# A change to a kernel

A Trainium2 kernel in raw Bass. Each change is traced through the code before it is run; then its result is given, and at the end why.

## The inputs

From the reference program:

~~~python
kernel_name = 'mk_xattn_seq_d4_seqx_r8_d3ba6f'
~~~

The reference program's inputs, by name, type and shape:

~~~text
x: float32 [32, 64, 256]
ctx_2048: float32 [32, 64, 256]
mask_1x1xSxS2_fc1: float32 [1, 1, 64, 64]
mask_Bx1xSxS2_ff1: float32 [32, 1, 64, 64]
mask_BxS2_bf1: bool [32, 64]
L0_xattn_ln1_s: float32 [256]
L0_xattn_ln1_b: float32 [256]
L0_xattn_w_qkv: float32 [256, 768]
L0_xattn_b_qkv: float32 [768]
L0_xattn_w_ao: float32 [256, 256]
L0_xattn_b_ao: float32 [256]
L0_xattn_ln2_s: float32 [256]
L0_xattn_ln2_b: float32 [256]
L0_xattn_w_q: float32 [256, 256]
L0_xattn_b_q: float32 [256]
L0_xattn_w_kv: float32 [256, 512]
L0_xattn_b_kv: float32 [512]
L0_xattn_w_co: float32 [256, 256]
L0_xattn_b_co: float32 [256]
L0_xattn_ln3_s: float32 [256]
L0_xattn_ln3_b: float32 [256]
L0_xattn_w1: float32 [256, 1024]
L0_xattn_b1: float32 [1024]
L0_xattn_w2: float32 [1024, 256]
L0_xattn_b2: float32 [256]
L1_xattn_ln1_w: float32 [256]
L1_xattn_ln1_b: float32 [256]
L1_xattn_ln2_w: float32 [256]
L1_xattn_ln2_b: float32 [256]
L1_xattn_maa_x: float32 [256]
L1_xattn_maa_w1: float32 [256, 160]
L1_xattn_maa_w2: float32 [5, 32, 256]
L1_xattn_maa_stack: float32 [1, 5, 256]
L1_xattn_time_decay: float32 [256]
L1_xattn_td_w1: float32 [256, 64]
L1_xattn_td_w2: float32 [64, 256]
L1_xattn_u: float32 [32, 8, 1]
L1_xattn_Wr: float32 [256, 256]
L1_xattn_Wk: float32 [256, 256]
L1_xattn_Wv: float32 [256, 256]
L1_xattn_Wg: float32 [256, 256]
L1_xattn_Wo: float32 [256, 256]
L1_xattn_gn_w: float32 [256]
L1_xattn_gn_b: float32 [256]
L1_xattn_ffn_maa_k: float32 [256]
L1_xattn_ffn_maa_r: float32 [256]
L1_xattn_Wfk: float32 [256, 256]
L1_xattn_Wfr: float32 [256, 256]
L1_xattn_Wfv: float32 [256, 256]
L2_xattn_ln1_scale: float32 [256]
L2_xattn_ln1_offset: float32 [256]
L2_xattn_wq1: float32 [256, 2048]
L2_xattn_bq1: float32 [2048]
L2_xattn_wk1: float32 [256, 2048]
L2_xattn_bk1: float32 [2048]
L2_xattn_wv1: float32 [256, 2048]
L2_xattn_bv1: float32 [2048]
L2_xattn_wo1: float32 [2048, 256]
L2_xattn_bo1: float32 [256]
L2_xattn_bias_k1: float32 [1, 1, 16, 128]
L2_xattn_bias_v1: float32 [1, 1, 16, 128]
L2_xattn_ln2_scale: float32 [256]
L2_xattn_ln2_offset: float32 [256]
L2_xattn_wq2: float32 [256, 2048]
L2_xattn_bq2: float32 [2048]
L2_xattn_wk2: float32 [256, 2048]
L2_xattn_bk2: float32 [2048]
L2_xattn_wv2: float32 [256, 2048]
L2_xattn_bv2: float32 [2048]
L2_xattn_wo2: float32 [2048, 256]
L2_xattn_bo2: float32 [256]
L2_xattn_bias_k2: float32 [1, 1, 16, 128]
L2_xattn_bias_v2: float32 [1, 1, 16, 128]
L2_xattn_ln_mlp_scale: float32 [256]
L2_xattn_ln_mlp_offset: float32 [256]
L2_xattn_w_fc1: float32 [256, 1024]
L2_xattn_b_fc1: float32 [1024]
L2_xattn_w_fc2: float32 [1024, 256]
L2_xattn_b_fc2: float32 [256]
L3_xattn_ln1_w: float32 [256]
L3_xattn_ln1_b: float32 [256]
L3_xattn_q_w: float32 [256, 256]
L3_xattn_q_b: float32 [256]
L3_xattn_k_w: float32 [256, 256]
L3_xattn_k_b: float32 [256]
L3_xattn_v_w: float32 [256, 256]
L3_xattn_v_b: float32 [256]
L3_xattn_cproj_w: float32 [256, 256]
L3_xattn_cproj_b: float32 [256]
L3_xattn_ln2_w: float32 [256]
L3_xattn_ln2_b: float32 [256]
L3_xattn_fc_w: float32 [256, 1024]
L3_xattn_fc_b: float32 [1024]
L3_xattn_proj_w: float32 [1024, 256]
L3_xattn_proj_b: float32 [256]
~~~

## The kernel

This version passes the check below. Parts that the changes do not touch are left out, as marked.

~~~python
import numpy as np
import concourse.bass as bass
from concourse import mybir
from contextlib import ExitStack
P = 128
D = 256
KT = D // P
NSEQ, SEQ = 32, 64
CHUNKS = 4
NB = NSEQ // CHUNKS
TOK = NB * SEQ
NT = TOK // P
HF = 4 * D
MT = HF // P
# ... lines 15 to 17 left out
H2 = 16
KX = SEQ + 1
# ... lines 20 to 25 left out
QK_OWN = [(0, True), (0, False), (1, True), (1, False)]
# ... lines 27 to 43 left out
NCOL = _at
ROWS = ["L0_bv_s", "L0_b_ao", "L0_bv_c", "L0_b_co", "L0_b2", "L2_bo1", "L2_bo2", "L2_bf2",
# ... lines 46 to 52 left out
NCONST = _at
WRES = [("L0_qkv", KT * 3 * D), ("L0_ao", KT * D), ("L0_q", KT * D), ("L0_kv", KT * 2 * D), ("L0_co", KT * D),
        ("L1_m1", KT * 160), ("L1_m2a", D), ("L1_m2b", D), ("L1_td1", KT * 64), ("L1_td2", D),
        ("L1_W", 8 * KT * D), ("L3_qkv", 3 * KT * D), ("L3_c", KT * D)]
WAT = {}
_at = 0
for _n, _w in WRES:
    WAT[_n] = (_at, _w)
    _at += _w
NWRES = _at
def build(nc, t_x, t_ctx, t_state, t_ltor, t_cross, t_bmask, t_cols, t_rows, t_consts, t_wres, t_mlp,
# ... lines 64 to 68 left out
    ctx = ExitStack()
    with ctx:
        def sb(name, cols, dt=f32):
            return ctx.enter_context(nc.sbuf_tensor(name, [P, cols], dt))[:, :]
        def view(ap, pat, **kw):
            return ap.rearrange(pat, **kw)
        cols = sb("cols", NCOL)
        rows = view(sb("rows", len(ROWS) * D), "p (r d) -> p r d", d=D)
        consts = sb("consts", NCONST)
        wres = sb("wres", NWRES)
        mlp_w = sb("mlp_w", KT * HF + MT * D)
        X = view(sb("X", NT * D), "p (t d) -> p t d", d=D)
        xn = view(sb("xn", NT * D), "p (t d) -> p t d", d=D)
        gn = xn.rearrange("p t d -> p (t d)").rearrange("p (c n) -> p c n", c=KT)
        ctxT = view(sb("ctxT", KT * TOK), "p (k n) -> p k n", k=KT)
        hT = view(sb("hT", KT * TOK), "p (k n) -> p k n", k=KT)
# ... lines 85 to 89 left out
        w2ring = view(sb("w2ring", 3 * 3 * KT * P), "p (s w) -> p s w", s=3)
        b2ring = view(sb("b2ring", 3 * 2 * P), "p (s w d) -> p s w d", s=3, w=2)
        dbv = view(sb("dbv", 2 * P), "p (s d) -> p s d", s=2)
        m_self = sb("m_self", SEQ)
        m_cross = view(sb("m_cross", NT * SEQ), "p (t k) -> p t k", t=NT)
        m_key8 = view(sb("m_key8", NT * SEQ, mybir.dt.uint8), "p (t k) -> p t k", t=NT)
# ... lines 96 to 99 left out
        s0 = view(sb("s0", KT * NB * S8), "p (k b j) -> p k b j", k=KT, b=NB)
        bst = view(sb("bst", NT * 6), "p (t s) -> p t s", t=NT)
        mv = view(sb("mv", NT * 2), "p (t s) -> p t s", t=NT)
        rstd = sb("rstd", NT)
# ... lines 104 to 112 left out
        def carve(layer, n):
            at = used.get(layer, 0)
            used[layer] = at + n
            assert used[layer] <= ARENA, (layer, used[layer])
            return arena[:, at:at + n]
        kbd = view(carve("att", KT * HG * TOK), "p (g h n) -> p g h n", g=KT, h=HG)
        T = view(carve("att", TR * TOK), "p (s h k) -> p s h k", s=TR, h=HG)
# ... lines 120 to 125 stand in the diff
        zA = carve("l1", TOK)
        zB = carve("l1", TOK)
        tw = carve("l1", TOK)
# ... lines 129 to 137 left out
        q2 = view(carve("l2", 2 * TOK), "p (s n) -> p s n", s=2)
# ... lines 139 to 142 left out
        c2T = view(carve("l2", H2 * TOK), "p (h n) -> p h n", h=H2)
        wo2 = view(carve("l2", H2 * D), "p (h d) -> p h d", h=H2)
        bank = [ctx.enter_context(nc.psum_tensor(f"bank{i}", [P, 512], f32)) for i in range(8)]
        RING = 6
        def col(name, k=0):
            return cols[:, COL[name] + k:COL[name] + k + 1]
        def row(name):
            return rows[:, ROWS.index(name), :]
# ... lines 151 to 156 left out
        ident = const("ident")
        sel = view(const("sel"), "p (j c) -> p j c", j=S8)
        hmask = const("headmask")
        w1 = view(mlp_w[:, 0:KT * HF], "p (k n) -> p k n", k=KT)
        w2 = view(mlp_w[:, KT * HF:], "p (m n) -> p m n", m=MT)
# ... lines 162 to 169 stand in the diff
            qk_mm qk_T kbd_dve kbd_pool v_mm v_bd att_scores att_scaled att_masked att_max att_sub att_exp
            att_tp att_PT att_pv att_out proj_mm
            mlp_up_mm mlp_act
# ... lines 173 to 175 left out
            l2_dbv l2_q_mm l2_q l2_k_mm l2_k l2_kb l2_v_mm l2_v l2_scores l2_max l2_sub l2_exp l2_prob_a
            l2_prob_b l2_rden l2_tp l2_PT l2_pv l2_c""".split()
        loop_sems = [sem(n) for n in names]
# ... lines 179 to 201 stand in the diff
                def take(pe, tag, stage, n):
                    i = ring["n"] % RING
                    ring["n"] += 1
                    if ring["freed"][i]:
                        pe.wait_ge(S[ring["freed"][i][0]], ring["freed"][i][1])
                    ring["freed"][i] = (stage, n)
                    ring["at"][tag] = i
                    return bank[i]
                def held(tag):
                    return bank[ring["at"][tag]]
# ... lines 212 to 227 stand in the diff
                            last = mm(b[0:rows_out, :], w[:, k, m0:m0 + rows_out], src[:, k, :],
                                      start=(k == 0), stop=(k == w.shape[1] - 1))
                        last.then_inc(S[signal], 1)
                    def out_proj(site, w, src, nk, before):
                        for t in range(NT):
                            before(t)
                            b = take(pe, ("proj", site, t), "x_updated", NT * site + t + 1)
                            for k in range(nk):
# ... lines 236 to 267 stand in the diff
                            if s < U:
                                g, t, n = s // NT, s % NT, U * a + s
                                if s == 0:
                                    pe.wait_ge(S["qk_T"], 4 * a + (2 if own else 3))
                                    pe.wait_ge(S["kbd_dve"], HG * (a + 1))
                                if s == NT:
                                    pe.wait_ge(S["qk_T"], 4 * a + 4)
                                    pe.wait_ge(S["kbd_pool"], HG * (a + 1))
# ... lines 276 to 282 stand in the diff
                                    last = mm(b[h * SEQ:(h + 1) * SEQ, :], qT[:, g, q0:q0 + SEQ], kbd[:, g, :, q0:q0 + SEQ],
                                              start=True, stop=True)
                                last.then_inc(S["att_scores"], 1)
                            if LAG <= s < U + LAG:
# ... lines 287 to 289 left out
                                for h in range(4):
                                    last = nc.tensor.transpose(b[:, h * P:(h + 1) * P],
                                                               T[:, n % TR, 2 * h:2 * h + 2, :].rearrange("p h k -> p (h k)"), ident)
                                last.then_inc(S["att_tp"], 1)
                            if s >= LAG + 1:
# ... lines 295 to 300 left out
                                for h in range(4):
                                    o = slice(32 * h, 32 * h + 32)
                                    for half in range(2):
                                        mm(b[o, half * SEQ:(half + 1) * SEQ], vbd[:, 2 * t + half, 4 * g + h, :],
                                           PTs[:, n % 2, h, half * SEQ:(half + 1) * SEQ], start=True, stop=True,
                                           tile_position=(0, 32 * h))
# ... lines 307 to 331 stand in the diff
                    m1 = weight("L1_m1")
                    pe.wait_ge(S["l1_xm0"], KT)
# ... lines 334 to 392 left out
                    for c in range(KT):
                        pe.wait_ge(S["l1_gn"], c + 1)
                        b = take(pe, ("gn", c), "l1_gn_T", c + 1)
                        for t in range(NT):
                            last = nc.tensor.transpose(b[:, t * P:(t + 1) * P], gn[:, c, t * P:(t + 1) * P], ident)
# ... lines 398 to 405 left out
                    for t in range(NT):
                        b = take(pe, ("rr", t), "l1_rr", t + 1)
                        for k in range(KT):
                            last = mm(b[:, 0:D], xm[:, 1, k, t * P:(t + 1) * P], l1w[:, 6, k, :], start=(k == 0), stop=(k == KT - 1))
                        last.then_inc(S["l1_rr_mm"], 1)
                    pe.wait_ge(S["l1_kk"], KT)
                    out_proj(4, l1w[:, 7], aT, KT, lambda t: None)
                    def cross2(z, L, site):
                        def head_w(n):
# ... lines 415 to 420 stand in the diff
                            w = head_w(n)
                            pe.wait_ge(S[f"w2_in{n % 3}"], 32 * (n // 3 + 1))
                            linear(("k2", n), w[:, 1], ctxT, 0, "l2_k_mm", "l2_k", n + 1)
                            b = take(pe, ("v2", n), "l2_v", n + 1)
                            for t in range(NT):
                                for k in range(KT):
                                    last = mm(b[:, t * P:(t + 1) * P], ctxT[:, k, t * P:(t + 1) * P], w[:, 2, k, :],
                                              start=(k == 0), stop=(k == KT - 1))
                            last.then_inc(S["l2_v_mm"], 1)
                        def scores(h):
                            n = H2 * z + h
                            pe.wait_ge(S["l2_q"], n + 1)
                            pe.wait_ge(S["l2_k"], n + 1)
                            pe.wait_ge(S["l2_kb"], n + 1)
                            b = take(pe, ("s2", n), "l2_sub", n + 1)
                            for t in range(NT):
                                for half in range(2):
                                    q0 = t * P + half * SEQ
                                    last = mm(b[half * SEQ:(half + 1) * SEQ, t * KX:(t + 1) * KX], q2[:, n % 2, q0:q0 + SEQ],
                                              k2[:, n % 2, 2 * t + half, :], start=True, stop=True)
                            last.then_inc(S["l2_scores"], 1)
                        def turn(h):
                            n = H2 * z + h
                            pe.wait_ge(S["l2_prob_a"], n + 1)
                            pe.wait_ge(S["l2_prob_b"], n + 1)
                            b = take(pe, ("tp2", n), "l2_PT", n + 1)
                            for t in range(NT):
                                last = nc.tensor.transpose(b[:, t * P:(t + 1) * P], pbd[:, n % 2, t, :], ident)
                            last.then_inc(S["l2_tp"], 1)
                        def weigh(h):
                            n = H2 * z + h
                            pe.wait_ge(S["l2_PT"], n + 1)
                            pe.wait_ge(S["l2_v"], n + 1)
                            b = take(pe, ("pv2", n), "l2_c", n + 1)
# ... lines 455 to 493 stand in the diff
                            if n == (0 if own else KT):
                                norm(L, ln_s, ln_b)
                            act.wait_ge(S["qk_mm"], 4 * a + n + 1)
                            out, b = (kT, bk) if key else (qT, bq)
                            A(out[:, m, :], held(("qk", a, n))[:, :], ACT.Identity, bias=col(b, m)).then_inc(S["qk_T"], 1)
# ... lines 499 to 510 left out
                    def mlp(m, bias, func):
# ... lines 512 to 535 left out
                    for c in range(KT):
                        act.wait_ge(S["l1_dec_mm"], c + 1)
                        A(dtmp[:, c, :], held(("dec", c))[:, :], ACT.Exp, bias=col("L1_time_decay", c)).then_inc(S["l1_dec"], 1)
                        act.wait_ge(S["l1_dec"], 2 * c + 1)
                        A(wdec[:, c, :].rearrange("p (b s) -> p b s", s=SLOT)[:, :, 1:SLOT],
                          dtmp[:, c, :].rearrange("p (b s) -> p b s", s=SEQ), ACT.Exp, scale=-1.0).then_inc(S["l1_dec"], 1)
# ... lines 542 to 548 stand in the diff
                        act.wait_ge(S["l1_var"], c + 1)
                        A(gn_sd, gn_var, ACT.Sqrt).then_inc(S["l1_sd"], 1)
# ... lines 551 to 568 left out
                    def cross2(z, L, bq, bk, ln_s, ln_b):
                        def query(h):
                            n = H2 * z + h
                            act.wait_ge(S["l2_q_mm"], n + 1)
                            if n >= 2:
                                act.wait_ge(S["l2_scores"], n - 1)
                            A(q2[:, n % 2, :], held(("q2", n))[:, :], ACT.Identity, bias=col(bq, h)).then_inc(S["l2_q"], 1)
                        def keys(h):
                            n = H2 * z + h
                            act.wait_ge(S["l2_k_mm"], n + 1)
                            if n == 0:
                                act.wait_ge(S["x_updated"], 5 * NT)
                            if n >= 2:
                                act.wait_ge(S["l2_scores"], n - 1)
                            A(k2[:, n % 2, :, 0:SEQ], held(("k2", n))[:, :].rearrange("p (b k) -> p b k", b=NB), ACT.Identity,
                              bias=col(bk, h)).then_inc(S["l2_k"], 1)
# ... lines 585 to 597 stand in the diff
                            A(PT2[:, n % 2].rearrange("p t q -> p (t q)"), held(("tp2", n))[:, :], ACT.Copy).then_inc(S["l2_PT"], 1)
                    cross2(0, 5, "L2_bq1", "L2_bk1", "L2_ln1_s", "L2_ln1_b")
# ... lines 600 to 606 left out
                def _(dve):
                    V = nc.vector
                    steps = [0]
                    def settle(ins):
                        steps[0] += 1
# ... lines 612 to 617 stand in the diff
                                dve.wait_ge(S["proj_mm"], NT * site + t + 1)
                                y = held(("proj", site, t))[:, 0:D]
# ... lines 620 to 624 left out
                                if biased is not None:
                                    dve.wait_ge(S["x_biased"], biased + 1)
                                V.tensor_tensor(X[:, t, :], X[:, t, :], y, ALU.add).then_inc(S["x_updated"], 1)
                            if 1 <= s <= NT and L is not None:
# ... lines 629 to 641 stand in the diff
                        for h in range(HG):
                            V.tensor_scalar(kbd[:, 0, h, :], kT[:, 0, :], hmask[:, h:h + 1], None, ALU.mult).then_inc(S["kbd_dve"], 1)
                        def values():
                            for g in range(NT // 2):
                                dve.wait_ge(S["v_mm"], 2 * a + g + 1)
                                for half in range(2):
                                    for par in range(2):
                                        src = held(("v", a, g))[half * SEQ:(half + 1) * SEQ, :].rearrange(
                                            "p (t h r d) -> p t h r d", t=2, h=8, r=2)[:, :, :, par, :]
                                        brow = row(bv)[half * SEQ:(half + 1) * SEQ, :].rearrange(
                                            "p (h r d) -> p h r d", h=8, r=2)[:, :, par, :].unsqueeze(1).to_broadcast([SEQ, 2, 8, 16])
                                        dst = vbd[par * SEQ:(par + 1) * SEQ, 4 * g + half:4 * g + half + 3:2, :, par * 16:(par + 1) * 16]
                                        V.tensor_tensor(dst, src, brow, ALU.add).then_inc(S["v_bd"], 1)
# ... lines 655 to 657 left out
                        for s in range(U + LAG + 1):
# ... lines 659 to 674 left out
                            if s >= LAG + 1:
# ... lines 676 to 678 left out
                                b = held(("pv", n))
                                settle(V.reciprocal(rden[:, n % 2, :], b[:, P:2 * P]))
# ... lines 681 to 687 stand in the diff
                    attention(1, "L0_bv_c", lambda t: m_cross[:, t, :])
# ... lines 689 to 695 stand in the diff
                        V.tensor_tensor(o[:, :, 1:SEQ], h[:, :, 0:SEQ - 1], h[:, :, 1:SEQ], ALU.subtract)
                        settle(V.tensor_tensor(o[:, :, 0:1], st, h[:, :, 0:1], ALU.subtract))
                    dve.wait_ge(S["ctxT_ready"], KT)
                    shift(3, 1)
# ... lines 700 to 706 stand in the diff
                        for c in range(KT):
                            dve.wait_ge(S["l1_y_mm"], KT * i + c + 1)
# ... lines 709 to 762 left out
                    for c in range(KT):
                        dve.wait_ge(S["l1_gn_T"], c + 1)
                        dve.wait_ge(S["l1_rkvg"], 4 * KT)
                        V.tensor_tensor(aT[:, c, :], dtmp[:, c, :], gateT[:, c, :], ALU.mult).then_inc(S["l1_gated"], 1)
                    renew(3, None, 4)
                    shift(4, 0)
                    for k, name in enumerate(("L1_fmk", "L1_fmr")):
# ... lines 770 to 776 stand in the diff
                        dve.wait_ge(S["l1_relu"], c + 1)
                        V.tensor_tensor(aT[:, c, :], dtmp[:, c, :], dtmp[:, c, :], ALU.mult).then_inc(S["l1_kk"], 1)
                    renew(4, None, 5, gate=True)
                    def cross2(z, biv):
                        def value(h):
                            n = H2 * z + h
                            dve.wait_ge(S["l2_v_mm"], n + 1)
# ... lines 784 to 828 left out
                def _(pool):
                    G = nc.gpsimd
                    steps = [0]
                    def settle(ins):
                        steps[0] += 1
                        ins.then_inc(S["pool_step"], 1)
                        pool.wait_ge(S["pool_step"], steps[0])
                    def power(out, var, n, signal):
                        settle(G.tensor_scalar(out, var, 1.0, EPS, ALU.mult, ALU.add))
                        G.tensor_tensor(out, out, neghalf.to_broadcast([P, n]), ALU.pow).then_inc(S[signal], 1)
                    def norm(L):
                        for t in range(NT):
                            pool.wait_ge(S["ln_mv"], NT * L + t + 1)
                            if L:
                                pool.wait_ge(S["ln_xn"], NT * (L - 1) + t + 1)
# ... lines 844 to 850 stand in the diff
                        pool.wait_ge(S["qk_T"], 4 * a + (3 if a == 0 else 2))
                        for h in range(HG):
                            G.tensor_scalar(kbd[:, 1, h, :], kT[:, 1, :], hmask[:, h:h + 1], 1.0, ALU.mult, ALU.mult).then_inc(S["kbd_pool"], 1)
                        U = KT * NT
                        for s in range(U + 1):
# ... lines 856 to 860 left out
                            if s >= 1:
                                n = U * a + s - 1
                                pool.wait_ge(S["att_max"], n + 1)
                                G.tensor_tensor(T[:, n % TR], T[:, n % TR], nmax[:, n % TR, :].unsqueeze(2).to_broadcast([P, HG, SEQ]), ALU.add)\
                                    .then_inc(S["att_sub"], 1)
                    pool.wait_ge(s_small, SMALL)
# ... lines 867 to 873 stand in the diff
                    G.tensor_scalar(a_key, m_key, -1.0, NEG_BIG, ALU.add, ALU.mult).then_inc(S["masks_ready"], 1)
                    pool.wait_ge(S["masks_ready"], 3)
# ... lines 876 to 879 left out
                    norm(2)
                    bias(2, "L0_b2")
# ... lines 882 to 888 stand in the diff
                            G.tensor_tensor(o[:, :, 1:SEQ], h[:, :, 0:SEQ - 1], h[:, :, 1:SEQ], ALU.subtract).then_inc(S[signal], 1)
                            G.tensor_tensor(o[:, :, 0:1], st, h[:, :, 0:1], ALU.subtract).then_inc(S[signal], 1)
                    pool.wait_ge(S["ctxT_ready"], KT)
                    pool.wait_ge(S["x_updated"], 3 * NT)
                    G.memset(wdec.rearrange("p k (b s) -> p (k b) s", s=SLOT)[:, :, 0:1], 0.0).then_inc(S["slots_zero"], 1)
# ... lines 894 to 918 left out
                            G.tensor_tensor(dbv[:, n % 2, :], b2ring[:, n % 3, 0, :], b2ring[:, n % 3, 1, :], ALU.subtract).then_inc(S["l2_dbv"], 1)
# ... lines 920 to 942 left out
                    attention(2, lambda t: a_key[:, t, :])
                    norm(9)
# ... lines 945 to 963 stand in the diff
                            .then_inc(S[f"w2_in{n % 3}"], 16)
                    for n in range(3):
                        head_weights(n)
                    sp.wait_ge(S["x_updated"], 3 * NT)
                    sp.dma_start(mlp_w, t_mlp[1]).then_inc(S["mlp_in"], 16)
                    sp.wait_ge(S["x_updated"], 5 * NT)
                    sp.dma_start(flat(wo2), t_wo2[0]).then_inc(S["wo_in"], 16)
                    for n in range(3, 2 * H2):
                        if n == H2 + 3:
                            sp.wait_ge(S["x_updated"], 6 * NT)
                            sp.dma_start(flat(wo2), t_wo2[1]).then_inc(S["wo_in"], 16)
# ... lines 975 to 983 stand in the diff
    p = np.arange(P)
    sel = np.zeros((P, S8, P), np.float32)
# ... lines 986 to 995 left out
    return np.concatenate([parts[n].astype(np.float32) for n, _ in CONSTS], axis=1)
def kernel(**inputs):
# ... lines 998 to 1037 left out
    cols = np.concatenate([vec[n].reshape(-1, P).T for n in COL2 + COL8 + COL16], axis=1)
    rows = np.concatenate([vec[n].reshape(-1) for n in ROWS])
    m2 = L(1, "maa_w2")
    wres = {
# ... lines 1042 to 1050 left out
    wres = np.concatenate([wres[n] for n, _ in WRES], axis=1)
    mlp = np.stack([np.concatenate([rows_on_partitions(a), rows_on_partitions(b)], axis=1) for a, b in
                    ((L(0, "w1"), L(0, "w2")), (L(2, "w_fc1"), L(2, "w_fc2")), (L(3, "fc_w"), L(3, "proj_w")))])
    w2, b2, wo2 = [], [], []
# ... lines 1055 to 1059 left out
    arrays = {
        "x_in": tokens(x), "ctx_in": tokens(enc), "state": st,
        "ltor": g("mask_1x1xSxS2_fc1").reshape(SEQ, SEQ), "cross": tokens(g("mask_Bx1xSxS2_ff1").reshape(NSEQ, SEQ, SEQ)),
        "bmask": g("mask_BxS2_bf1").view(np.uint8).reshape(CHUNKS, NT, 2, SEQ).transpose(0, 2, 1, 3).reshape(CHUNKS, 2, NT * SEQ),
# ... lines 1064 to 1069 stand in the diff
    out = nc.dram_tensor("out_0", (CHUNKS, P, NT * D), mybir.dt.float32, kind="ExternalOutput").ap()
    build(nc, *args, out)
    r = run(nc, [{f"in_{k}": v for k, v in arrays.items()}], core_ids=[0]).results[0]["out_0"]
    return r.reshape(CHUNKS, P, NT, D).transpose(0, 2, 1, 3).reshape(NSEQ, SEQ, D)
~~~

## The check

Each version is built for the chip and then run in the instruction-level simulator with its race detector on. The run must end, and the outputs must be finite and agree with the reference within bounds. A version can fail by a data race, a semaphore race, a deadlock, NaN or inf, wrong values, a read of memory that it has not written, or a refusal by the build. The simulator fills memory that was never written with NaN and refuses most reads of bytes that still belong to an earlier tile.

## Change 1, to the kernel above

~~~diff
--- before.py
+++ after.py
@@ -120,6 +120,7 @@
         PTs = view(carve("att", 2 * TOK), "p (s h q) -> p s h q", s=2, h=4)
         rden = view(carve("att", 2 * P), "p (s q) -> p s q", s=2)
         ctx_tok = view(carve("att", NT * D), "p (t d) -> p t d", t=NT)
+        x_first = view(carve("att", NT * D), "p (t d) -> p t d", t=NT)
         gT = view(carve("mlp", MT * TOK), "p (m n) -> p m n", m=MT)
         sxT = view(carve("l1", KT * TOK), "p (k n) -> p k n", k=KT)
         xm = view(carve("l1", 2 * KT * TOK), "p (s k n) -> p s k n", s=2, k=KT)
@@ -162,8 +163,9 @@
         l1w = view(weight("L1_W", 1)[:, 0, :], "p (w k n) -> p w k n", w=8, k=KT)
         def sem(name):
             return ctx.enter_context(nc.semaphore(name))
-        s_small, s_wl0, s_wl1, s_wl3, s_once = map(sem, ("vectors_in", "w_l0_in", "w_l1_in", "w_l3_in", "preset"))
-        names = """x_in ctx_in state_in mask_in mlp_in wo_in w2_in0 w2_in1 w2_in2 out_done
+        s_small, s_qkv, s_wl0, s_wl1, s_wl3, s_once, s_ctx0, s_chunk0 = map(
+            sem, ("vectors_in", "w_qkv_in", "w_l0_in", "w_l1_in", "w_l3_in", "preset", "ctx0_in", "chunk0_in"))
+        names = """next_in mlp_in wo_in w2_in0 w2_in1 w2_in2 out_done
             masks_ready slots_zero ctx_tp ctxT_ready
             dve_step pool_step act_step
             ln_mv ln_rstd ln_xn ln_tp ln_hT x_biased x_updated
@@ -179,23 +181,42 @@
         S = dict(zip(names, loop_sems))
         nums = [s.num for s in loop_sems]
         assert nums == list(range(nums[0], nums[0] + len(nums)))
+        def flat(ap):
+            return ap.rearrange("p a b -> p (a b)")
+        def load_chunk(queue, c, first, rest):
+            queue.dma_start(flat(ctx_tok), c(t_ctx)).then_inc(first, 16)
+            queue.dma_start(flat(x_first), c(t_x)).then_inc(rest, 16)
+            queue.dma_start(flat(m_cross), c(t_cross)).then_inc(rest, 16)
+            for half in range(2):
+                queue.dma_start(flat(m_key8[half * SEQ:(half + 1) * SEQ]),
+                                c(t_bmask)[half, :].partition_broadcast(SEQ)).then_inc(rest, 16)
+            queue.dma_start(s0.rearrange("p k b j -> p (k b j)"), c(t_state)).then_inc(rest, 16)
+        def load_weights(queue, s, first, last):
+            a, b = WAT[first][0], WAT[last][0] + WAT[last][1]
+            queue.dma_start(wres[:, a:b], t_wres[:, a:b]).then_inc(s, 16)
         with nc.Block() as block:
             @block.sync
             def _(sp):
-                sp.dma_start(consts, t_consts).then_inc(s_small, 16)
-                sp.dma_start(cols, t_cols).then_inc(s_small, 16)
-                sp.dma_start(m_self[0:SEQ, :], t_ltor).then_inc(s_small, 16)
-                sp.dma_start(m_self[SEQ:P, :], t_ltor).then_inc(s_small, 16)
-                sp.dma_start(rows.rearrange("p r d -> p (r d)"), t_rows.partition_broadcast(P)).then_inc(s_small, 16)
-                for s, first, last in ((s_wl0, "L0_qkv", "L0_co"), (s_wl1, "L1_m1", "L1_W"), (s_wl3, "L3_qkv", "L3_c")):
-                    a, b = WAT[first][0], WAT[last][0] + WAT[last][1]
-                    sp.dma_start(wres[:, a:b], t_wres[:, a:b]).then_inc(s, 16)
+                sp.dma_start(consts[:, 0:P], t_consts[:, 0:P]).then_inc(s_small, 16)
+                load_chunk(sp, lambda t: t[0], s_ctx0, s_chunk0)
+                load_weights(sp, s_wl1, "L1_m1", "L1_W")
+            @block.scalar
+            def _(act):
+                act.dma_start(cols, t_cols).then_inc(s_small, 16)
+                load_weights(act, s_qkv, "L0_qkv", "L0_qkv")
+                act.dma_start(m_self[0:SEQ, :], t_ltor).then_inc(s_small, 16)
+                act.dma_start(m_self[SEQ:P, :], t_ltor).then_inc(s_small, 16)
+                act.dma_start(consts[:, P:], t_consts[:, P:]).then_inc(s_small, 16)
+                act.dma_start(rows.rearrange("p r d -> p (r d)"), t_rows.partition_broadcast(P)).then_inc(s_small, 16)
+                load_weights(act, s_wl0, "L0_ao", "L0_co")
+                load_weights(act, s_wl3, "L3_qkv", "L3_c")
             @block.gpsimd
             def _(pool):
                 nc.gpsimd.memset(neghalf, -0.5).then_inc(s_once, 1)
                 nc.gpsimd.memset(vbd, 0.0).then_inc(s_once, 1)
                 nc.gpsimd.memset(pbd, 0.0).then_inc(s_once, 1)
-        SMALL, ONCE = 5 * 16, 3
+        SMALL, ONCE = 6 * 16, 3
+        CHUNK0 = 5 * 16
         with nc.Fori(0, CHUNKS) as chunk:
             with nc.Block() as block:
                 ring = {"n": 0, "freed": [None] * RING, "at": {}}
@@ -212,16 +233,46 @@
                 @block.tensor
                 def _(pe):
                     mm = nc.tensor.matmul
-                    def transposes(tag, src, need, tp, used_by, n_used):
-                        b = [take(pe, (tag, k), used_by, n_used + k + 1) for k in range(KT)]
+                    def transposes():
+                        b = [take(pe, ("ctx", k), "ctxT_ready", k + 1) for k in range(KT)]
                         for t in range(NT):
-                            need(t)
                             for k in range(KT):
-                                last = nc.tensor.transpose(b[k][:, t * P:(t + 1) * P], src[:, t, k * P:(k + 1) * P], ident)
+                                last = nc.tensor.transpose(b[k][:, t * P:(t + 1) * P], ctx_tok[:, t, k * P:(k + 1) * P], ident)
                                 if t == NT - 1:
-                                    last.then_inc(S[tp], 1)
-                    def norm(L):
-                        transposes(("ln", L), xn, lambda t: pe.wait_ge(S["ln_xn"], NT * L + t + 1), "ln_tp", "ln_hT", KT * L)
+                                    last.then_inc(S["ctx_tp"], 1)
+                    def norm(L, before_last=None):
+                        b = [take(pe, ("ln", L, half), "ln_hT", 2 * KT * L + KT * (half + 1)) for half in range(2)]
+                        for t in range(NT):
+                            if t == NT - 1 and before_last:
+                                before_last()
+                            pe.wait_ge(S["ln_xn"], NT * L + t + 1)
+                            for k in range(KT):
+                                o = k * TOK // 2 + t % 2 * P
+                                last = nc.tensor.transpose(b[t // 2][:, o:o + P], xn[:, t, k * P:(k + 1) * P], ident)
+                                if t % 2:
+                                    last.then_inc(S["ln_tp"], 1)
+                    def norm_and_linears(L, jobs):
+                        banks = {}
+                        def half(job, part):
+                            tag, w, m0, signal, used_by, n = job
+                            if part == 0:
+                                banks[tag] = take(pe, tag, used_by, n)
+                            h = slice(part * TOK // 2, (part + 1) * TOK // 2)
+                            for k in range(KT):
+                                last = mm(banks[tag][:, h], w[:, k, m0:m0 + P], hT[:, k, h], start=(k == 0), stop=(k == KT - 1))
+                            if part:
+                                last.then_inc(S[signal], 1)
+                        early = len(jobs) // 2
+                        def before_last():
+                            pe.wait_ge(S["ln_hT"], 2 * KT * L + KT)
+                            for job in jobs[:early]:
+                                half(job, 0)
+                        norm(L, before_last)
+                        for job in jobs[early:]:
+                            half(job, 0)
+                        pe.wait_ge(S["ln_hT"], 2 * KT * (L + 1))
+                        for job in jobs:
+                            half(job, 1)
                     def linear(tag, w, src, m0, signal, used_by, n, rows_out=P):
                         b = take(pe, tag, used_by, n)
                         for k in range(w.shape[1]):
@@ -236,32 +287,28 @@
                                 last = mm(b[:, 0:D], src[:, k, t * P:(t + 1) * P], w[:, k, :],
                                           start=(k == 0), stop=(k == nk - 1))
                             last.then_inc(S["proj_mm"], 1)
-                    def values(a, wv, kv_src):
-                        for g in range(NT // 2):
-                            b = take(pe, ("v", a, g), "v_bd", 8 * a + 4 * (g + 1))
-                            for i in range(2):
-                                t = 2 * g + i
-                                for k in range(KT):
-                                    last = mm(b[:, i * D:(i + 1) * D], kv_src[:, k, t * P:(t + 1) * P], wv[:, k, :],
-                                              start=(k == 0), stop=(k == KT - 1))
-                            last.then_inc(S["v_mm"], 1)
+                    def values(a, wv, kv_src, g):
+                        b = take(pe, ("v", a, g), "v_bd", 8 * a + 4 * (g + 1))
+                        for i in range(2):
+                            t = 2 * g + i
+                            for k in range(KT):
+                                last = mm(b[:, i * D:(i + 1) * D], kv_src[:, k, t * P:(t + 1) * P], wv[:, k, :],
+                                          start=(k == 0), stop=(k == KT - 1))
+                        last.then_inc(S["v_mm"], 1)
                     def attention(a, L, site, wq, wk, wv, kv_src, w_out):
                         def project(m, key, n):
                             w, src = (wk, kv_src) if key else (wq, hT)
                             linear(("qk", a, n), w, src, m * P, "qk_mm", "qk_T", 4 * a + n + 1)
                         own = kv_src is hT
                         if own:
-                            norm(L)
-                            pe.wait_ge(S["ln_hT"], KT * (L + 1))
-                            project(0, True, 0)
-                            project(0, False, 1)
-                            project(1, True, 2)
+                            norm_and_linears(L, [(("qk", a, n), wk if key else wq, m * P, "qk_mm", "qk_T", 4 * a + n + 1)
+                                                 for n, (m, key) in enumerate(QK_OWN[:3])])
                         else:
                             project(0, True, 0)
                             project(1, True, 1)
-                            norm(L)
-                            values(a, wv, kv_src)
-                            pe.wait_ge(S["ln_hT"], KT * (L + 1))
+                            norm(L, lambda: values(a, wv, kv_src, 0))
+                            values(a, wv, kv_src, 1)
+                            pe.wait_ge(S["ln_hT"], 2 * KT * (L + 1))
                             project(0, False, 2)
                         U = KT * NT
                         for s in range(U + LAG + 1):
@@ -276,7 +323,8 @@
                                 if s == 2:
                                     project(1, False, 3)
                                     if own:
-                                        values(a, wv, kv_src)
+                                        for i in range(NT // 2):
+                                            values(a, wv, kv_src, i)
                                 b = take(pe, ("s", n), "att_scaled", n + 1)
                                 for h in range(2):
                                     q0 = t * P + h * SEQ
@@ -307,25 +355,28 @@
                                     last = mm(b[o, P:2 * P], const("ones2"), PTs[:, n % 2, h, :], start=True, stop=True,
                                               tile_position=(0, 32 * h))
                                 last.then_inc(S["att_pv"], 1)
+                        if a == 0:
+                            pe.wait_ge(s_wl0, 16)
                         out_proj(site, w_out, aT, KT, lambda t: pe.wait_ge(S["att_out"], U * a + NT + t + 1))
                     def mlp(m, L, site):
                         pe.wait_ge(S["mlp_in"], 16 * (m + 1))
-                        pe.wait_ge(S["ln_hT"], KT * (L + 1))
-                        for i in range(MT):
+                        norm_and_linears(L, [(("mlp", m, i), w1, i * P, "mlp_up_mm", "mlp_act", MT * m + i + 1)
+                                             for i in range(4)])
+                        for i in range(4, MT):
                             linear(("mlp", m, i), w1, hT, i * P, "mlp_up_mm", "mlp_act", MT * m + i + 1)
                         pe.wait_ge(S["mlp_act"], MT * (m + 1))
                         out_proj(site, w2, gT, MT, lambda t: None)
                     pe.wait_ge(s_small, SMALL)
-                    pe.wait_ge(S["ctx_in"], 16)
-                    transposes("ctx", ctx_tok, lambda t: None, "ctx_tp", "ctxT_ready", 0)
-                    pe.wait_ge(s_wl0, 16)
+                    pe.wait_ge(s_ctx0, 16)
+                    transposes()
+                    pe.wait_ge(s_qkv, 16)
                     pe.wait_ge(s_once, ONCE)
                     qkv = weight("L0_qkv")
                     attention(0, 0, 0, qkv[:, :, 0:D], qkv[:, :, D:2 * D], qkv[:, :, 2 * D:3 * D], hT, weight("L0_ao"))
                     pe.wait_ge(S["ctxT_ready"], KT)
+                    pe.wait_ge(s_wl0, 16)
                     kv = weight("L0_kv")
                     attention(1, 1, 1, weight("L0_q"), kv[:, :, 0:D], kv[:, :, D:2 * D], ctxT, weight("L0_co"))
-                    norm(2)
                     mlp(0, 2, 2)
                     norm(3)
                     pe.wait_ge(s_wl1, 16)
@@ -415,6 +466,7 @@
                             return w2ring[:, n % 3, :].rearrange("p (w k d) -> p w k d", w=3, k=KT)
                         def query(h):
                             n = H2 * z + h
+                            pe.wait_ge(S[f"w2_in{n % 3}"], 32 * (n // 3 + 1))
                             linear(("q2", n), head_w(n)[:, 0], hT, 0, "l2_q_mm", "l2_q", n + 1)
                         def keys_values(h):
                             n = H2 * z + h
@@ -455,39 +507,58 @@
                             for t in range(NT):
                                 last = mm(b[:, t * P:(t + 1) * P], v2[:, n % 2, t, :], PT2[:, n % 2, t, :], start=True, stop=True)
                             last.then_inc(S["l2_pv"], 1)
+                        def project(t, heads):
+                            if heads[0] == 0:
+                                take(pe, ("proj", site, t), "x_updated", NT * site + t + 1)
+                            b = held(("proj", site, t))
+                            for h in heads:
+                                last = mm(b[:, 0:D], c2T[:, h, t * P:(t + 1) * P], wo2[:, h, :],
+                                          start=(h == 0), stop=(h == H2 - 1), skip_group_check=True)
+                            if heads[-1] == H2 - 1:
+                                last.then_inc(S["proj_mm"], 1)
                         keys_values(0)
-                        norm(L)
-                        pe.wait_ge(S["ln_hT"], KT * (L + 1))
-                        query(0)
-                        for h in range(H2):
+                        pe.wait_ge(S[f"w2_in{(H2 * z + 1) % 3}"], 32 * ((H2 * z + 1) // 3 + 1))
+                        norm_and_linears(L, [(("q2", H2 * z + h), head_w(H2 * z + h)[:, 0], 0, "l2_q_mm", "l2_q", H2 * z + h + 1)
+                                             for h in range(2)])
+                        for h in range(H2 - 1):
                             scores(h)
-                            if h + 1 < H2:
-                                keys_values(h + 1)
+                            if h >= 1:
+                                query(h + 1)
+                            keys_values(h + 1)
                             if h >= 1:
                                 weigh(h - 1)
-                            if h + 1 < H2:
-                                query(h + 1)
                             turn(h)
+                        early, late = range(H2 - 2), range(H2 - 2, H2)
+                        scores(H2 - 1)
+                        weigh(H2 - 2)
+                        pe.wait_ge(S["wo_in"], 16 * (z + 1))
+                        pe.wait_ge(S["l2_c"], H2 * z + len(early))
+                        project(0, early)
+                        turn(H2 - 1)
+                        project(1, early)
                         weigh(H2 - 1)
-                        pe.wait_ge(S["wo_in"], 16 * (z + 1))
+                        project(2, early)
                         pe.wait_ge(S["l2_c"], H2 * (z + 1))
-                        out_proj(site, wo2, c2T, H2, lambda t: None)
+                        for t in range(NT - 1):
+                            project(t, late)
+                        project(NT - 1, range(H2))
                     cross2(0, 5, 5)
                     cross2(1, 6, 6)
-                    norm(7)
                     mlp(1, 7, 7)
                     pe.wait_ge(s_wl3, 16)
                     w3 = weight("L3_qkv", 1)[:, 0, :].rearrange("p (w k n) -> p w k n", w=3, k=KT)
                     attention(2, 8, 8, w3[:, 0], w3[:, 1], w3[:, 2], ctxT, weight("L3_c"))
-                    norm(9)
                     mlp(2, 9, 9)
                 @block.scalar
                 def _(act):
                     A = nc.scalar.activation
                     def norm(L, s, b):
-                        for k in range(KT):
-                            act.wait_ge(S["ln_tp"], KT * L + k + 1)
-                            A(hT[:, k, :], held((("ln", L), k))[:, :], ACT.Identity, bias=col(b, k), scale=col(s, k)).then_inc(S["ln_hT"], 1)
+                        for half in range(2):
+                            h = slice(half * TOK // 2, (half + 1) * TOK // 2)
+                            for k in range(KT):
+                                act.wait_ge(S["ln_tp"], 2 * KT * L + KT * (half + 1))
+                                A(hT[:, k, h], held(("ln", L, half))[:, k * TOK // 2:(k + 1) * TOK // 2],
+                                  ACT.Identity, bias=col(b, k), scale=col(s, k)).then_inc(S["ln_hT"], 1)
                     def attention(a, L, bq, bk, ln_s, ln_b):
                         own = a == 0
                         for n, (m, key) in enumerate(QK_OWN if own else QK_ENC):
@@ -542,7 +613,7 @@
                     rkvg(2, vT, ACT.Copy)
                     rkvg(3, qT, ACT.Copy)
                     rkvg(4, gateT, ACT.Silu)
-                    act.wait_ge(S["state_in"], 16)
+                    act.wait_ge(s_chunk0, CHUNK0)
                     def gn_roots(c):
                         act.wait_ge(S["l1_cent"], c + 1)
                         A(gnsq, gn[:, c, :], ACT.Square).then_inc(S["l1_sq"], 1)
@@ -585,13 +656,15 @@
                         keys(0)
                         norm(L, ln_s, ln_b)
                         query(0)
+                        query(1)
                         for h in range(H2):
                             n = H2 * z + h
                             act.wait_ge(S["l2_sub"], n + 1)
                             A(E2[:, n % 2], E2[:, n % 2], ACT.Exp, scale=float(P) ** -0.5).then_inc(S["l2_exp"], 1)
                             if h + 1 < H2:
+                                if h >= 1:
+                                    query(h + 1)
                                 keys(h + 1)
-                                query(h + 1)
                             act.wait_ge(S["l2_tp"], n + 1)
                             if n >= 2:
                                 act.wait_ge(S["l2_pv"], n - 1)
@@ -612,6 +685,7 @@
                         ins.then_inc(S["dve_step"], 1)
                         dve.wait_ge(S["dve_step"], steps[0])
                     def renew(site, biased, L, gate=False):
+                        src = x_first if site is None else X
                         for s in range(NT + 2):
                             if s < NT and site is not None:
                                 t = s
@@ -629,13 +703,13 @@
                                 t = s - 1
                                 if site is not None:
                                     dve.wait_ge(S["x_updated"], NT * site + t + 1)
-                                settle(V.bn_stats(bst[:, t, :], X[:, t, :]))
+                                settle(V.bn_stats(bst[:, t, :], src[:, t, :]))
                                 V.bn_aggr(mv[:, t, :], bst[:, t, :]).then_inc(S["ln_mv"], 1)
                             if s >= 2 and L is not None:
                                 t = s - 2
                                 dve.wait_ge(S["ln_mv"], NT * L + t + 1)
                                 dve.wait_ge(S["ln_rstd"], NT * L + t + 1)
-                                V.tensor_scalar(xn[:, t, :], X[:, t, :], mv[:, t, 0:1], rstd[:, t:t + 1], ALU.subtract, ALU.mult)\
+                                V.tensor_scalar(xn[:, t, :], src[:, t, :], mv[:, t, 0:1], rstd[:, t:t + 1], ALU.subtract, ALU.mult)\
                                     .then_inc(S["ln_xn"], 1)
                     def attention(a, bv, mult):
                         dve.wait_ge(S["qk_T"], 4 * a + 1)
@@ -681,7 +755,7 @@
                                 V.tensor_tensor(aT[:, g, t * P:(t + 1) * P], b[:, 0:P], rden[:, n % 2, :], ALU.mult).then_inc(S["att_out"], 1)
                     dve.wait_ge(s_small, SMALL)
                     dve.wait_ge(s_once, ONCE)
-                    dve.wait_ge(S["x_in"], 16)
+                    dve.wait_ge(s_chunk0, CHUNK0)
                     renew(None, None, 0)
                     attention(0, "L0_bv_s", lambda t: m_self)
                     renew(0, 0, 1)
@@ -689,7 +763,7 @@
                     renew(1, 1, 2)
                     renew(2, 2, 3)
                     def shift(L, state_row):
-                        dve.wait_ge(S["ln_hT"], KT * L + 1)
+                        dve.wait_ge(S["ln_hT"], 2 * KT * L + KT + 1)
                         h = hT[:, 0, :].rearrange("p (b s) -> p b s", s=SEQ)
                         o = sxT[:, 0, :].rearrange("p (b s) -> p b s", s=SEQ)
                         st = ctxT[:, 0, :].rearrange("p (b s) -> p b s", s=SEQ)[:, :, state_row:state_row + 1]
@@ -700,7 +774,7 @@
                     for c in range(KT):
                         if c:
                             dve.wait_ge(S["l1_sx"], 2)
-                        dve.wait_ge(S["ln_hT"], 3 * KT + c + 1)
+                        dve.wait_ge(S["ln_hT"], 7 * KT + c + 1)
                         V.scalar_tensor_tensor(xm[:, 1, c, :], sxT[:, c, :], col("L1_maa_x", c), hT[:, c, :], ALU.mult, ALU.add)\
                             .then_inc(S["l1_xm0"], 1)
                     for i, f in enumerate(FS):
@@ -770,7 +844,7 @@
                         for c in range(KT):
                             if c:
                                 dve.wait_ge(S["l1_sx2"], 2)
-                            dve.wait_ge(S["ln_hT"], 4 * KT + c + 1)
+                            dve.wait_ge(S["ln_hT"], 9 * KT + c + 1)
                             V.scalar_tensor_tensor(xm[:, k, c, :], sxT[:, c, :], col(name, c), hT[:, c, :], ALU.mult, ALU.add)\
                                 .then_inc(S["l1_x2"], 1)
                     for c in range(KT):
@@ -844,7 +918,7 @@
                             power(rstd[:, t:t + 1], mv[:, t, 1:2], 1, "ln_rstd")
                     def bias(L, name):
                         pool.wait_ge(S["ln_xn"], NT * (L + 1))
-                        G.tensor_tensor(X, X, row(name).unsqueeze(1).to_broadcast([P, NT, D]), ALU.add).then_inc(S["x_biased"], 1)
+                        G.tensor_tensor(X, x_first if L == 0 else X, row(name).unsqueeze(1).to_broadcast([P, NT, D]), ALU.add).then_inc(S["x_biased"], 1)
                     def attention(a, add):
                         if a == 2:
                             pool.wait_ge(S["x_updated"], 8 * NT)
@@ -867,7 +941,7 @@
                     pool.wait_ge(s_once, ONCE)
                     norm(0)
                     bias(0, "L0_b_ao")
-                    pool.wait_ge(S["mask_in"], 3 * 16)
+                    pool.wait_ge(s_chunk0, CHUNK0)
                     G.tensor_scalar(a_self, m_self, 10000.0, -10000.0, ALU.mult, ALU.add).then_inc(S["masks_ready"], 1)
                     G.tensor_scalar(a_cross, m_cross, 10000.0, -10000.0, ALU.mult, ALU.add).then_inc(S["masks_ready"], 1)
                     settle(G.tensor_copy(m_key, m_key8))
@@ -882,7 +956,7 @@
                     norm(3)
                     def shift(L, state_row, signal):
                         for c in range(1, KT):
-                            pool.wait_ge(S["ln_hT"], KT * L + c + 1)
+                            pool.wait_ge(S["ln_hT"], 2 * KT * L + KT + c + 1)
                             h = hT[:, c, :].rearrange("p (b s) -> p b s", s=SEQ)
                             o = sxT[:, c, :].rearrange("p (b s) -> p b s", s=SEQ)
                             st = ctxT[:, c, :].rearrange("p (b s) -> p b s", s=SEQ)[:, :, state_row:state_row + 1]
@@ -945,19 +1019,10 @@
                     bias(9, "L3_pb")
                 @block.sync
                 def _(sp):
-                    def flat(ap):
-                        return ap.rearrange("p a b -> p (a b)")
-                    sp.dma_start(flat(X), t_x[chunk]).then_inc(S["x_in"], 16)
-                    sp.dma_start(flat(ctx_tok), t_ctx[chunk]).then_inc(S["ctx_in"], 16)
-                    sp.dma_start(flat(m_cross), t_cross[chunk]).then_inc(S["mask_in"], 16)
-                    for half in range(2):
-                        sp.dma_start(flat(m_key8[half * SEQ:(half + 1) * SEQ]),
-                                     t_bmask[chunk, half, :].partition_broadcast(SEQ)).then_inc(S["mask_in"], 16)
-                    sp.dma_start(s0.rearrange("p k b j -> p (k b j)"), t_state[chunk]).then_inc(S["state_in"], 16)
                     sp.dma_start(mlp_w, t_mlp[0]).then_inc(S["mlp_in"], 16)
                     def head_weights(n):
                         if n >= 3:
-                            sp.wait_ge(S["l2_q_mm"], n - 2)
+                            sp.wait_ge(S["l2_v_mm"], n - 2)
                             sp.wait_ge(S["l2_dbv"], n - 2)
                         sp.dma_start(w2ring[:, n % 3, :], t_w2[n]).then_inc(S[f"w2_in{n % 3}"], 16)
                         sp.dma_start(b2ring[:, n % 3].rearrange("p w d -> p (w d)"), t_b2[n].partition_broadcast(P))\
@@ -975,9 +1040,12 @@
                         head_weights(n)
                     sp.wait_ge(S["x_updated"], 8 * NT)
                     sp.dma_start(mlp_w, t_mlp[2]).then_inc(S["mlp_in"], 16)
-                    sp.wait_ge(S["x_updated"], 10 * NT)
-                    sp.dma_start(t_out[chunk], flat(X)).then_inc(S["out_done"], 16)
-                    sp.wait_ge(S["out_done"], 16)
+                    load_chunk(sp, lambda t: t[1:CHUNKS + 1][chunk], S["next_in"], S["next_in"])
+                    sp.wait_ge(S["next_in"], 16 + CHUNK0)
+                    for t in range(NT):
+                        sp.wait_ge(S["x_updated"], 9 * NT + t + 1)
+                        sp.dma_start(t_out[chunk][:, t * D:(t + 1) * D], X[:, t, :]).then_inc(S["out_done"], 16)
+                    sp.wait_ge(S["out_done"], 16 * NT)
             nc.gpsimd.sem_clear(range(nums[0], nums[0] + len(nums)))
             nc.all_engine_barrier()
 def shape_constants():
@@ -1064,6 +1132,8 @@
         "cols": cols, "rows": rows, "consts": shape_constants(), "wres": wres, "mlp": mlp,
         "w2": np.concatenate(w2), "b2": np.concatenate(b2), "wo2": np.stack(wo2),
     }
+    for k in ("x_in", "ctx_in", "state", "cross", "bmask"):
+        arrays[k] = np.concatenate([arrays[k], arrays[k][:1]])
     arrays = {k: np.ascontiguousarray(v) for k, v in arrays.items()}
     nc = bacc.Bacc("TRN2", target_bir_lowering=False, num_devices=1)
     args = [nc.dram_tensor(f"in_{k}", v.shape, mybir.dt.from_np(v.dtype), kind="ExternalInput").ap() for k, v in arrays.items()]
~~~

### Trace

1. Hunks in order.
- Arena: `x_first`, NT*D = 1024 columns, carved from "att".
- Semaphores: `s_qkv`, `s_ctx0`, `s_chunk0` join the permanent ones; `x_in`, `ctx_in`, `state_in` and `mask_in` go, and `next_in` comes.
- Prologue: loads split over the SP and ACT queues; `SMALL` = 96, `CHUNK0` = 80.
- PE: norm uses two banks by token half; `norm_and_linears` interleaves half-width linears; `values` takes `g`; waits on `s_wl0` move.
- PE cross2: queries 0 and 1 move into the norm, `query(h+1)` goes before `keys_values(h+1)`, and the output projection is split into early and late heads.
- ACT: norm by halves; query order changed.
- DVE and Pool: `x_first` is the first source; new `ln_hT` thresholds; `s_chunk0` waits.
- SP: next-chunk prefetch, `head_weights` waits on `l2_v_mm`, and the output goes out per t.
- Host: five input arrays gain a fifth chunk.

2. Prologue counts. `s_small` gets consts[:,0:P], cols, two m_self, consts[:,P:] and rows: 6*16 = 96 = `SMALL`. `s_chunk0` gets x_first, m_cross, two mask halves and s0: 80 = `CHUNK0`. Every wait asks for the full sum, so the mixed SP and ACT completion order does not matter. `s_ctx0` reaches 16. PE waits `s_qkv` before the qkv weights and `s_wl0` before L0_ao, L0_q, L0_kv and L0_co.

3. Are prefetched buffers still in use? `load_chunk` follows `sp.wait_ge(S["x_updated"], 8 * NT)`, after L1, both cross2 and mlp(1). During attention(2) the att carves are disjoint from ctx_tok and x_first. mlp(2) writes gT at columns 0..4095, while kbd alone covers KT*HG*TOK = 8192 columns if HG is 8 (T's shape with k = SEQ forces this). m_cross serves attention(1); m_key8 is copied early under `settle`. `next_in` gets 6*16 = 96 = 16 + CHUNK0, so the data lands before the next trip. Chunk 3 reads index 4, which the host's concatenation supplies. The ARENA size is not printed; the l2 carves include 8192 + 4096 columns, so its limit cannot be formed here.

4. Who writes X first? Pool's bias(0) writes all of X from x_first after ln_xn >= 4; DVE waits x_biased before adding. The previous trip's output DMAs finish through `out_done` >= 64, four DMAs of 16. That is closed.

5. Norm by halves, L = 0. t=0,1 fill bank half 0 at columns k*256 + (t%2)*128; increments at odd t give ln_tp = 2, then 4. ACT waits 2 and then 4, and reads columns k*256..k*256+255. ln_hT goes 1,2 for half 0 and 3,4 for half 1. Part 0 of a job waits 2KT*L+KT = 2 and reads columns 0..255; part 1 waits 4. For L = 3, a full hT[:,c] needs 12+2+c+1, which matches `7 * KT + c + 1`; L = 4 gives 9*KT. Shift likewise. Any ln_hT wait inside left-out lines cannot be checked.

6. `first_mm` in the split linears: part 0 finishes both k before part 1 starts in other columns of that bank. The Trainium skill's PSUM page says `first_mm` clears bits, not data, so the finished first half survives. ACT reads the bank only after part 1's increment.

7. Ring in norm_and_linears for mlp: two ln banks plus four jobs make six, no bank is taken twice. In attention 0: ctx 0,1; ln 2,3; jobs 4,5,0; the last needs ctxT_ready 1. Its writer is in left-out lines, so the order against qk_T is unseen.

8. cross2 ring, z = 0: k0, v0, ln, ln, q0, q1, then s0 on k0's bank. A middle trip takes s, q, k, v, pv, tp, six banks, each reusing its own kind. The tail takes s15, pv14, proj0, tp15, proj1, pv15, proj2, proj3 on slots freed by l2_sub, l2_c, l2_k, l2_v, l2_c, l2_PT, l2_sub 16 and l2_c 15. The held proj0..2 slots are not retaken before their late heads. Early heads 0..13 wait l2_c = 14, late ones 16. `start=(h == 0)` occurs once per bank.

9. Weight ring: is a w2ring slot reloaded only after its last reader? The wait is now `sp.wait_ge(S["l2_v_mm"], n - 2)` plus `l2_dbv` >= n - 2. For a middle head, n = 5, the slot held head 2. PE issues `query(2)` then `keys_values(2)`, so v_mm = 3 implies the query was read: matmuls complete in program order. Head 1: its query is in the norm and kv(1) follows in the loop, also good.

10. Head 0 has another order. PE runs `keys_values(0)`, whose last matmul gives l2_v_mm = 1, and only then `norm_and_linears(L, [(("q2", H2 * z + h), head_w(H2 * z + h)[:, 0], ...`. The query of head 0 therefore reads w2ring slot 0, third w=0, after v_mm is already 1. SP for n = 3 waits x_updated >= 5*NT (20), l2_v_mm >= 1 and l2_dbv >= 1, then writes the whole of `w2ring[:, 0, :]`. x_updated 20 comes before the last norm step of L = 5, and PE must still pass ln_xn and ln_hT 22 and 24. Neither orders the query's reads before the DMA.

11. Does `l2_dbv` close this? Its instruction reads only b2ring, `b2ring[:, n % 3, 0, :]` minus `[..., 1, :]`. The Pool lines before it are left out. Pool's norm(5) or bias(5) in front would imply at most ln_xn 24, which PE's last transposes also wait for; the second halves of the query follow still later. Only a Pool wait on l2_exp or similar ahead of dbv(0) would close it, and nothing printed shows one. The removed wait `l2_q_mm` was the direct edge.

12. The same at z = 1: kv(16) gives v_mm = 17, then the norm, then q16 from slot 16 % 3 = 1. SP's n = 19 waits x_updated 24, v_mm 17 and dbv 17, then overwrites slot 1. Unordered again. The added w2_in waits do not help: they order a load before a read, not a read before the next load.

13. Weighing: counts, banks and prefetch close as far as printed. The open fault is the refill of w2ring by head 3 (and 19) against the matmuls of query 0 (and 16). The race detector should meet this as a DMA write against a PE read with no order, whatever the timing. Wrong queries would follow only if the DMA won. The forecast is a data race, with the unseen place of dbv(0) on Pool as the main doubt.

Verdict before the run: it fails with a data race (chance of passing: 22 in 100).

### Result

The version failed with a data race.

~~~text
RaceCondition: Single-core race (core 0)
READ(w2ring) without proper synchronization with prior op WRITE(w2ring) that updates w2_in0 to 48, but this READ only waited on w2_in0 >= 32. The prior op is SDMA packets on HWDGE queue of SP (qSPDynamicHW) engines 0,1,2,3,4,5,6,7,8,9,10,11,12,13,14,15 (#17 on engine 0).
Prior Instruction I-5958 :  SP DMACopy wait:S[l2_dbv]>=1 out=[dt.float32@w2ring_set:[[2304, 128], [1, 768]]] in=[dt.float32@in_w2_set+294912:[[768, 128], [1, 768]]] queue=qSPDynamicHW mode=Copy oob_is_err=True cce_op=AluOpType.bypass single_packet=False ant_dge_precooked=True  update:S[w2_in0]+=16
Current Instruction I-1004 :  PE Matmult wait:S[x_updated]>=19 out=[dt.float32@bank3_set:[[512, 128], [1, 256]]] in=[dt.float32@hT_set:[[1024, 128], [1, 256]], dt.float32@w2ring_set:[[2304, 128], [1, 128]]] start_tensor_calc=True stop_tensor_calc=False tile_size=(128, 128) tile_position=(0, 0) 
~~~

## Trying a fix

Step 10 found it. The write at `in_w2_set+294912` = 3*128*768 is head 3's refill, raising `w2_in0` from 32 to 48. The read, into columns 0..255 of `bank3`, is part 0 of query 0; `x_updated>=19` only frees its bank. The refill must follow both readers.

~~~diff
--- before.py
+++ after.py
@@ -1023,4 +1023,5 @@
                     def head_weights(n):
                         if n >= 3:
+                            sp.wait_ge(S["l2_q_mm"], n - 2)
                             sp.wait_ge(S["l2_v_mm"], n - 2)
                             sp.wait_ge(S["l2_dbv"], n - 2)
~~~

With `l2_q_mm` and `l2_v_mm` both at n - 2, head n - 3 has finished every read of the slot, in either order of query and keys; n = 19 then also waits for query 16. No cycle appears: before refill 3 the PE needs only heads 0 to 2, and before refill 19 only heads up to 18. The main doubt is a second fault behind the first, in the new ring order, the prefetch or left-out lines. Chance of passing: 83 in 100.

The patched version passed the check.

The run confirms that the added `l2_q_mm` wait closes the race; the patched version was not run on a chip. The patch cures the fault: `l2_v_mm` still covers the heads whose query comes first. For those heads the added wait adds no order. Given up is only that refills 3 and 19 may start before queries 0 and 16 end, which was the fault. Moving `keys_values(0)` behind `norm_and_linears` would be another place, at the cost of its early start, but only if ACT's `keys(0)` moves behind its `norm` too. Otherwise ACT waits in `keys(0)` for `l2_k_mm` while PE waits for `ln_hT`, which is a deadlock. That form was not run.

## Why change 1 failed

A buffer may be refilled only after its last reader, and one semaphore stands for all readers only where its signal comes last. Before the change, `query` followed `keys_values` for every head, so `l2_q_mm` covered both. The rule comes from the message and the code. A chip is exposed too: the Trainium skill's DMA page leaves ordering to semaphores, so head 3's weights can land before query 0 reads.

The trace in hindsight. Steps 10 and 11 decided it. Step 8 has one false item: its list "l2_sub, l2_c, l2_k" gives pv14's slot to `l2_c`. Recounted from the message's bank 3 for query 0, s15 takes slot 3 and pv14 slot 4, last held by query 15, so the wait is `l2_q` 16. The conclusion of that step is unaffected. The doubt about an unseen Pool wait before the first `l2_dbv` is settled: the refill waits for that count and is still unordered. Head 19 against query 16, in step 12, is not in the message; the added wait covers it as well. The ARENA size was on left-out lines, and the build accepted the carves.

To carry over. When a buffer-refill wait is moved from one reader's semaphore to another's, check that the chosen reader is last for every trip, the peeled first head of each layer included, and not just in the steady loop. Where it is not last, wait for both readers.
